# A change to a kernel

A Trainium2 kernel in raw Bass. Each change is traced through the code before it is run; then its result is given, and at the end why.

## The inputs

From the reference program:

~~~python
kernel_name = 'mk_conv_seq_d4_conv_nchw256_r4_854a8d'
~~~

The reference program's inputs, by name, type and shape:

~~~text
x: float32 [8, 64, 32, 32]
L0_conv_ln1_scale: float32 [64]
L0_conv_ln1_bias: float32 [64]
L0_conv_w_qkv: float32 [64, 192]
L0_conv_b_qkv: float32 [192]
L0_conv_w_proj: float32 [64, 64]
L0_conv_b_proj: float32 [64]
L0_conv_rel_bias_table: float32 [225, 8]
L0_conv_ln2_scale: float32 [64]
L0_conv_ln2_bias: float32 [64]
L0_conv_w_mlp1: float32 [64, 256]
L0_conv_b_mlp1: float32 [256]
L0_conv_w_mlp2: float32 [256, 64]
L0_conv_b_mlp2: float32 [64]
L1_conv_bias: float32 [64]
L1_conv_up_filter: float32 [12, 12]
L1_conv_down_filter: float32 [12, 12]
L2_conv_W_in: float32 [8, 32]
L2_conv_W_x: float32 [16, 33]
L2_conv_W_dt: float32 [1, 16]
L2_conv_b_dt: float32 [16]
L2_conv_A_logs: float32 [16, 16]
L2_conv_Ds: float32 [16]
L2_conv_W_out: float32 [16, 8]
L2_conv_gn_w: float32 [64]
L2_conv_gn_b: float32 [64]
L3_conv_ln_w: float32 [64]
L3_conv_ln_b: float32 [64]
L3_conv_skip_scale: float32 [1]
L3_conv_proj_w: float32 [64, 64]
L3_conv_proj_b: float32 [64]
L3_conv_in_w: float32 [64, 16]
L3_conv_conv_w: float32 [32, 1, 4]
L3_conv_conv_b: float32 [32]
L3_conv_xproj_w: float32 [36, 32]
L3_conv_dt_w: float32 [32, 4]
L3_conv_dt_b: float32 [32]
L3_conv_A_log: float32 [32, 16]
L3_conv_Dp: float32 [32]
L3_conv_out_w: float32 [16, 32]
L3_conv_fc1_w: float32 [256, 64]
L3_conv_fc1_b: float32 [256]
L3_conv_fc2_w: float32 [64, 256]
L3_conv_fc2_b: float32 [64]
~~~

## The kernel

This version passes the check below. Parts that the changes do not touch are left out, as marked.

~~~python
from contextlib import ExitStack
import numpy as np
import concourse.bass as bass
from concourse import mybir
F32 = mybir.dt.float32
F32R = mybir.dt.float32r
ALU = mybir.AluOpType
ACT = mybir.ActivationFunctionType
AX = mybir.AxisListType
ds = bass.ds
B, C, H, W = 8, 64, 32, 32
P = 128
# ... lines 13 to 49 left out
def wait(eng, sem, value):
    if isinstance(value, int) and value <= 0:
        return
    eng.wait_ge(sem, value)
def live(p, n):
    return not isinstance(p, int) or 0 <= p < n
# ... lines 56 to 183 left out
class Scope:
    def __init__(self, nc, ctx):
        self.nc, self.ctx = nc, ctx
    def sb(self, name, shape, dt=F32):
        return self.ctx.enter_context(self.nc.sbuf_tensor(name, shape, dt))
    def banks(self, name, n, shape=(P, N), dt=F32):
        return [self.ctx.enter_context(self.nc.psum_tensor(f"{name}{k}", list(shape), dt)) for k in range(n)]
    def sem(self, name):
        return self.nc.alloc_semaphore(name=name)
def reserve(nc, ctx, groups, tag=""):
    m = Scope(nc, ctx)
    found, tiles = {}, {}
    for group in groups:
        at, width = layout(CONST[group])
        t, loaded = m.sb(f"k_{group}{tag}", [P, width]), m.sem(f"k_{group}{tag}_in")
# ... lines 199 to 209 left out
def layernorm(nc, consts, tag, src, dst, scale_name, bias_name, arrived=None, shared=None):
    with ExitStack() as ctx:
# ... lines 212 to 216 left out
        centered, squared, var_done, logged, rstd_done, norm_done, out_done = (
            m.sem(tag + x) for x in ("centered", "squared", "var", "logged", "rstd", "norm", "out"))
# ... lines 219 to 251 left out
        def _(dve):
            dve.wait_ge(const_in, 16)
            for n in range(CHUNKS):
                dve.wait_ge(rstd_done, n + 1)
                dve.wait_ge(squared, n + 1)
                dve.tensor_tensor(normed[:, n % 2], center[n % DEEP][:], rstd[:, n % DEEP],
                                  ALU.mult).then_inc(norm_done, 1)
                dve.wait_ge(norm_done, n + 1)
                dve.tensor_scalar(dst[:, n * N:(n + 1) * N], normed[:, n % 2], c[scale_name], c[bias_name],
                                  ALU.mult, ALU.add).then_inc(out_done, 1)
# ... lines 262 to 266 left out
def attention(nc, consts, rel, rel_in, xn, x):
    with ExitStack() as ctx:
# ... lines 269 to 284 left out
        bias_done, zeroed, bq_done = (m.sem("a_" + x) for x in ("bias", "zeroed", "bq"))
        win_done, qk_done, v_done, q_out, k_out, v_out, y_done, x_done, mix_done = (
            m.sem("a_" + x) for x in ("win", "qk", "v", "qout", "kout", "vout", "y", "x", "mix"))
        keys_done, s_done, added, top_done, shifted, exp_done, inv_done, scaled_done, t_done, t_out, o_done = (
            m.sem("a_" + x) for x in ("keys", "s", "added", "top", "shifted", "exp", "inv", "scaled", "t", "tout", "o"))
        R = WROW
        LAG_Q, LAG_V, LAG_K, LAG_S, LAG_E, LAG_T, LAG_TO, LAG_O, LAG_N, LAG_M, LAG_Y = 1, 3, 3, 4, 5, 6, 6, 7, 9, 10, 11
# ... lines 292 to 413 left out
        def _(dve):
            dve.wait_ge(const_in, 16)
            dve.tensor_scalar(bq_scaled[:], c["bq"], float(HD) ** -0.5, None, ALU.mult).then_inc(bq_done, 1)
# ... lines 417 to 419 left out
            def body(s, u):
                p = s - LAG_V
                if u % R == LAG_V and live(p, PAIRS):
# ... lines 423 to 427 left out
                    for k2 in range(2):
                        dve.tensor_tensor(vals[:, par, :, 2 * k2:2 * k2 + 2],
                                          v[:, :, None, 32 * k2:32 * k2 + 32].to_broadcast([P, R * HALVES, 2, 32]),
                                          mask[:, None].to_broadcast([P, R * HALVES, 2, 32]),
                                          ALU.mult).then_inc(v_out, R // 2)
                p = s - LAG_S
                if live(p, PAIRS):
# ... lines 435 to 438 left out
                    dve.tensor_tensor(logit[:, b].rearrange("p a b -> p (a b)"), ps_s[b][:],
                                      bias[:].rearrange("p a b -> p (a b)"), ALU.add).then_inc(added, 1)
# ... lines 441 to 443 left out
                if (u - LAG_N) % R == R - 1 and live(p, PAIRS):
# ... lines 445 to 450 left out
                    dve.tensor_tensor(scaled[:], ps_o[par][:, 0:ROWCOLS], inv[:], ALU.mult).then_inc(scaled_done, R)
                p = s - LAG_Y
                if (u - LAG_Y) % R == R - 1 and live(p, PAIRS):
# ... lines 454 to 456 left out
                    dve.scalar_tensor_tensor(out=x[:, cols], in0=ps_o[par][:, 0:ROWCOLS], scalar=c["bp"], in1=x[:, cols],
                                             op0=ALU.add, op1=ALU.add).then_inc(x_done, R)
            skewed(dve, PAIRS, UN, PEEL, body)
        @block.gpsimd
        def _(pool):
            pool.memset(qs[:], 0.0).then_inc(zeroed, 1)
            pool.wait_ge(const_in, 16)
            def body(s, u):
                p = s - LAG_K
                if live(p, PAIRS):
# ... lines 467 to 469 left out
                    pool.tensor_tensor(keys[:, b],
                                       ks[:, par, None, w * WIN:(w + 1) * WIN].to_broadcast([P, HEADS, WIN]),
                                       c["kmask"][:, :, None].to_broadcast([P, HEADS, WIN]),
                                       ALU.mult).then_inc(keys_done, 1)
# ... lines 474 to 480 left out
def antialiased(nc, consts, x, xt, selr, ysel):
    with ExitStack() as ctx:
# ... lines 483 to 492 left out
        band_hi, band_lo, tp_done, pos_hi, tp_out, act_hi = (
            m.sem("f_" + t) for t in ("bandhi", "bandlo", "tp", "poshi", "tpout", "acthi"))
        up_done, lin_done, rect_done, clamped, act_done, acc_done, tile_done, back_done, x_done, tok_done, xt_done, split_done = (
            m.sem("f_" + t) for t in ("up", "lin", "rect", "clamped", "act", "acc", "tile", "back", "x", "tok", "xt", "split"))
        copied = m.sem("f_copied")
# ... lines 498 to 502 left out
        def _(pe):
# ... lines 504 to 530 left out
            def back(t):
# ... lines 532 to 546 left out
            for j in range(UPB + LAG + 2):
# ... lines 548 to 552 left out
                if rest == 0 and 0 <= t < TILES:
                    back(t)
# ... lines 555 to 593 left out
        def _(dve):
# ... lines 595 to 607 left out
            for j in range(UPB):
                dve.wait_ge(lin_done, j + 1)
                dve.scalar_tensor_tensor(out=rect[:, j % 2], in0=lin[:, j % 2], scalar=SLOPE, in1=lin[:, j % 2],
                                         op0=ALU.mult, op1=ALU.max).then_inc(rect_done, 1)
# ... lines 612 to 630 left out
            for t in range((UPB - 1 - KM - LAG - 2) // BLK + 1, TILES):
                put(t)
        @block.gpsimd
        def _(pool):
            for way in range(2):
                pool.wait_ge(band_hi, way + 1)
                pool.tensor_tensor(band_parts[:, way, 1], bands[way], band_parts[:, way, 0].bitcast(F32),
                                   ALU.subtract).then_inc(band_lo, 1)
STEPS = 64
UNROLL, PEEL = 8, 8
def prepare_a(m, tag, c, blocks_of_a):
    low, grown, neg = (m.sb(tag + t, [P, blocks_of_a]) for t in ("alow", "agrown", "aneg"))
    low_done, grown_done, neg_done = (m.sem(tag + t) for t in ("alowd", "agrownd", "anegd"))
    def on_vector(dve):
        dve.tensor_scalar(low[:], c["alog"], AMAX, None, ALU.min).then_inc(low_done, 1)
        dve.wait_ge(grown_done, 1)
        dve.tensor_scalar(neg[:], grown[:], -1.0, None, ALU.mult).then_inc(neg_done, 1)
    def on_scalar(act):
        act.wait_ge(low_done, 1)
        act.activation(grown[:], low[:], ACT.Exp).then_inc(grown_done, 1)
        act.wait_ge(neg_done, 1)
    return neg, on_vector, on_scalar
UNITS = 128
UNROLL2, PEEL2 = 16, 16
def skewed2(eng, body):
    for s in range(PEEL2):
        body(s, s)
    with eng.Fori(0, (UNITS - PEEL2) // UNROLL2) as r:
        for u in range(UNROLL2):
            body(r * UNROLL2 + (PEEL2 + u), u)
    for s in range(UNITS, UNITS + PEEL2):
        body(s, s % UNROLL2)
def scan2(nc, consts, x, xt, y, selr, ysel):
    with ExitStack() as ctx:
        m = Scope(nc, ctx)
        c, const_in = consts["l2"]
        NPX, PX = 2 * N // TOK, N // TOK
        wdt, bdt2, wskip = m.sb("s_wdtb", [P, P]), m.sb("s_bdt2", [P, 1]), m.sb("s_wskip", [P, HALVES, P])
        xp = m.sb("s_xp", [P, N])
        delta, du = m.sb("s_delta", [P, N]), m.sb("s_du", [P, N])
        ex, one, ln = (m.sb("s_" + t, [P, N]) for t in ("ex", "one", "ln"))
        negid = m.sb("s_negid", [P, P], F32R)
        parts_b, parts_c, parts_d, parts_u = (m.sb("s_parts" + t, [P, 2, 2, N], F32R) for t in "bcdu")
        fore, aft = m.sb("s_fore", [P, 2, NPX, TOK]), m.sb("s_aft", [P, 2, NPX, TOK])
        ahead, back = (m.sb("s_" + t, [P, 4, 2 * N]) for t in ("ahead", "back"))
        prod = m.sb("s_prod", [P, 2, 2 * N])
        bs, cs = m.sb("s_bs", [P, 2, 2, N]), m.sb("s_cs", [P, 4, 2, N])
        ps_d, ps_u = m.banks("s_pd", 1, (P, 2 * N))[0], m.banks("s_pu", 2, (P, 2 * N))
        ps_m, ps_y = (m.banks("s_p" + t, 1)[0] for t in "my")
        ready, zeroed = (m.sem("s_" + t) for t in ("ready", "zeroed"))
        xp_ps, xp_done, dt_ps, b_ps, c_ps, away_done, relu_done, ex_done, one_done, ln_done, grown_done, off_done, \
            log_done, delta_done, du_done, b_rest, c_rest = (m.sem("s_" + t) for t in (
                "xpps", "xpd", "dtps", "bps", "cps", "awayd", "relud", "exd", "oned", "lnd", "grownd", "offd",
                "logd", "deltad", "dud", "brest", "crest"))
        hi_d, hi_u, hi_b, hi_c, lo_d, lo_u, lo_b, lo_c = (
            m.sem("s_" + t) for t in ("hid", "hiu", "hib", "hic", "lod", "lou", "lob", "loc"))
        d_ps, fore_done, aft_done, u_rep, fed, ahead_done, back_done, prod_done, b_rep, b_copied, c_rep, \
            c_copied, y_part, y_done = (m.sem("s_" + t) for t in (
                "dps", "fored", "aftd", "urep", "fed", "aheadd", "backd", "prodd", "brepd", "bcop",
                "crepd", "ccop", "ypart", "ydone"))
# ... lines 691 to 702 stand in the diff
            def spread(banks, sels, images, parts):
                for part in range(2):
                    for bank, sel, image in zip(banks, sels, images):
                        rows = slice(image // 4 * 64, image // 4 * 64 + 64)
                        mm = pe.matmul(bank, selr[rows, sel * P:(sel + 1) * P], parts[rows, part], start=(part == 0),
                                       stop=(part == 1), tile_position=(image // 4 * 64, 0))
                return mm
            pe.matmul(ps_m[:], c["wxp"][:, 0:P], xt[:, 0:N], start=True, stop=True).then_inc(xp_ps, 8)
            pe.wait_ge(ready, 5)
            pe.wait_ge(xp_done, 8)
            pe.matmul(early_dt, wdt[:], xp[:], start=True, stop=True).then_inc(dt_ps, 8)
            pe.matmul(early_b, c["wb"], xp[:], start=True, stop=True).then_inc(b_ps, 8)
            pe.matmul(ps_y[:], c["wc"], xp[:], start=True, stop=True).then_inc(c_ps, 8)
            pe.wait_ge(hi_b, 8)
            pe.matmul(early_b, negid[:], parts_b[:, 0, 0], start=False, stop=True,
                      skip_group_check=True).then_inc(b_rest, 8)
            def body(s, u):
                k, par, gi = u % 8, u // 8, s - u % 8
                if isinstance(s, int) and s < 7:
                    return
                p, v = s - LAG_D, u - LAG_D
                def inputs():
                    half, j, g = place(v)
                    if v % 8 == 0:
                        pe.wait_ge(lo_u, p + 8)
                    wait(pe, back_done, p - 1)
                    bank = ps_u[v % 2]
                    spread((bank[:, 0:N], bank[:, N:2 * N]), (2 * j + g, 2 * j + 8 + g), (j, j + 4),
                           parts_u[:, half]).then_inc(u_rep, 1)
                if live(p, UNITS) and not (isinstance(s, int) and s == 8):
                    inputs()
                if k in (3, 4) and live(s, UNITS):
                    pe.wait_ge((hi_b, hi_c)[k - 3], gi + 8)
                    pe.matmul(ps_m[:], negid[:], (parts_b, parts_c)[k - 3][:, par, 0], start=False, stop=True,
                              skip_group_check=True).then_inc((b_rest, c_rest)[k - 3], 8)
                if live(p, UNITS):
                    if v % 8 == 0:
                        pe.wait_ge(lo_d, p + 8)
                    wait(pe, fore_done, p)
                    wait(pe, aft_done, p)
                    half, j, g = place(v)
                    spread((ps_d[:, 0:N], ps_d[:, N:2 * N]), (2 * j + g, 2 * j + 8 + g), (j, j + 4),
                           parts_d[:, half]).then_inc(d_ps, 1)
                if isinstance(s, int) and s == 8:
                    inputs()
                    pe.wait_ge(hi_c, 8)
                    pe.matmul(ps_y[:], negid[:], parts_c[:, 0, 0], start=False, stop=True,
                              skip_group_check=True).then_inc(c_rest, 8)
                q, w = s - LAG_B, u - LAG_B
                def states(i):
                    half, j, second = place(w)
                    bank = ps_m[:]
                    if w % 8 == second and i == 0:
                        pe.wait_ge((lo_b, lo_c)[second], q - second + 8)
                    if isinstance(q, int) and q == 0 and i == 1:
                        bank = early_dt
                        pe.wait_ge(relu_done, 8)
                    elif i == 1:
                        pe.wait_ge((b_copied, c_copied)[second], q - second + 1)
                    else:
                        if 1 <= k <= 4 and live(s, UNITS):
                            pe.wait_ge((xp_done, relu_done, lo_b, lo_c)[k - 1], gi + 8)
                        if second:
                            pe.wait_ge(b_copied, q + 1)
# ... lines 767 to 776 left out
                if live(o, UNITS):
                    _, j, g = place(u - LAG_Y)
                    if (u - LAG_Y) % 8 == 0:
                        wait(pe, y_done, o)
                        off = 8 * o if isinstance(o, int) else o * 8
# ... lines 782 to 785 left out
                    if isinstance(o, int) and o == UNITS - 1:
# ... lines 787 to 800 left out
                if k < 4 and live(s, UNITS):
                    if live(q, UNITS):
                        if w % 2:
                            pe.wait_ge(c_copied, q + 1)
                        else:
                            pe.wait_ge(b_copied, q + 2)
# ... lines 807 to 813 left out
                        pe.wait_ge(relu_done, gi + 8)
                        pe.matmul(ps_m[:], c["wb"], xp[:], start=True, stop=True).then_inc(b_ps, 8)
                    if k == 3:
                        pe.wait_ge(lo_b, gi + 8)
                        pe.matmul(ps_m[:], c["wc"], xp[:], start=True, stop=True).then_inc(c_ps, 8)
            skewed2(pe, body)
        @block.scalar
        def _(act):
            act.preload_act_table_set("natural_log_exp_and_others")
            act.wait_ge(xp_ps, 8)
            act.activation(xp[:].rearrange("p (n t) -> p n t", t=TOK),
                           ps_m[:].rearrange("p (t n) -> p n t", t=TOK), ACT.Copy).then_inc(xp_done, 8)
            act.wait_ge(dt_ps, 8)
            act.activation(ex[:], early_dt, ACT.Abs, bias=bdt2[:, 0:1]).then_inc(away_done, 8)
            act.activation(delta[:], early_dt, ACT.Relu, bias=bdt2[:, 0:1]).then_inc(relu_done, 8)
            act.wait_ge(away_done, 8)
            act.activation(ex[:], ex[:], ACT.Exp, scale=-1.0).then_inc(ex_done, 8)
            a_on_scalar(act)
            act.wait_ge(ex_done, 8)
            act.activation(one[:], ex[:], ACT.Copy, bias=1.0).then_inc(one_done, 8)
            act.wait_ge(one_done, 8)
            act.activation(ln[:], one[:], ACT.Ln).then_inc(ln_done, 8)
            act.wait_ge(ln_done, 8)
            act.activation(one[:], one[:], ACT.Copy, bias=-1.0).then_inc(grown_done, 8)
            act.wait_ge(b_ps, 8)
            act.activation(parts_b[:, 0, 0], early_b, ACT.Copy).then_inc(hi_b, 8)
            act.wait_ge(b_rest, 8)
            act.activation(parts_b[:, 0, 1], early_b, ACT.Copy).then_inc(lo_b, 8)
            act.wait_ge(delta_done, 8)
            act.activation(parts_d[:, 0, 0], delta[:], ACT.Copy).then_inc(hi_d, 8)
            def body(s, u):
                k, par, gi = u % 8, u // 8, s - u % 8
                if isinstance(s, int) and s < 7:
                    return
                def high_u():
                    act.wait_ge(du_done, gi + 8)
                    wait(act, u_rep, gi - 8)
                    act.activation(parts_u[:, par, 0], du[:], ACT.Copy).then_inc(hi_u, 8)
                o = s - LAG_E
                if (u - LAG_E) % 8 == 7 and live(o, UNITS):
                    act.wait_ge(y_part, o + 1)
                    off = (o - 7) * 8
                    act.activation(y[:].rearrange("p h (b n) -> p b h n", n=HW)[:, :, :, ds(off, PX)],
                                   ps_y[:].rearrange("p (b h n) -> p b h n", h=HALVES, n=PX),
                                   ACT.Copy).then_inc(y_done, 8)
                p, v = s - LAG_D, u - LAG_D
                q, w = s - LAG_B, u - LAG_B
                rates = ps_d[:].rearrange("p (n t) -> p n t", t=TOK)
                def states(i):
                    second, buf = w % 2, w % (4 + 4 * (w % 2)) // 2
                    if live(q, UNITS):
                        act.wait_ge((b_rep, c_rep)[second], q - second + i + 1)
                        if second:
                            wait(act, prod_done, q - 7)
                        else:
                            wait(act, fed, q - 2)
                        bank = early_dt if isinstance(q, int) and q == 0 and i == 1 else ps_m[:]
                        act.activation((bs, cs)[second][:, buf, i], bank,
                                       ACT.Copy).then_inc((b_copied, c_copied)[second], 1)
                if k in (3, 4) and live(s, UNITS):
# ... lines 874 to 879 stand in the diff
                    wait(act, ahead_done, p - 1)
                    act.activation(fore[:, b, :, 1:], rates[:, :, 1:], ACT.Exp,
                                   scale=aneg[:, g:g + 1]).then_inc(fore_done, 1)
                if isinstance(s, int) and s == 8:
                    act.wait_ge(c_ps, 8)
                    act.activation(parts_c[:, 0, 0], ps_y[:], ACT.Copy).then_inc(hi_c, 8)
                    act.wait_ge(c_rest, 8)
                    act.activation(parts_c[:, 0, 1], ps_y[:], ACT.Copy).then_inc(lo_c, 8)
                states(0)
                if live(p, UNITS):
                    wait(act, back_done, p - 1)
                    act.activation(aft[:, b, :, :TOK - 1], rates[:, :, :TOK - 1], ACT.Exp,
                                   scale=aneg[:, g:g + 1]).then_inc(aft_done, 1)
                if isinstance(s, int) and s == 7:
                    high_u()
                states(1)
                if not live(s, UNITS) or (isinstance(s, int) and s < 8):
                    return
                if k == 0:
                    act.wait_ge(xp_ps, gi + 8)
                    wait(act, c_ps, gi)
                    wait(act, du_done, gi)
                    act.activation(xp[:].rearrange("p (n t) -> p n t", t=TOK),
                                   ps_m[:].rearrange("p (t n) -> p n t", t=TOK), ACT.Copy).then_inc(xp_done, 8)
                if k == 1:
                    act.wait_ge(dt_ps, gi + 8)
                    wait(act, delta_done, gi)
                    act.activation(ex[:], ps_m[:], ACT.Abs, bias=bdt2[:, 0:1]).then_inc(away_done, 8)
                    wait(act, du_done, gi)
                    wait(act, hi_d, gi)
                    wait(act, lo_d, gi)
                    act.activation(delta[:], ps_m[:], ACT.Relu, bias=bdt2[:, 0:1]).then_inc(relu_done, 8)
                    act.wait_ge(away_done, gi + 8)
                    act.activation(ex[:], ex[:], ACT.Exp, scale=-1.0).then_inc(ex_done, 8)
                if k == 2:
                    act.wait_ge(b_ps, gi + 8)
                    wait(act, b_rep, gi - 8)
                    act.activation(parts_b[:, par, 0], ps_m[:], ACT.Copy).then_inc(hi_b, 8)
                    act.wait_ge(ex_done, gi + 8)
                    act.activation(one[:], ex[:], ACT.Copy, bias=1.0).then_inc(one_done, 8)
                if k == 3:
                    act.wait_ge(c_ps, gi + 8)
                    wait(act, c_rep, gi - 8)
                    act.activation(parts_c[:, par, 0], ps_m[:], ACT.Copy).then_inc(hi_c, 8)
                    act.wait_ge(one_done, gi + 8)
                    act.activation(ln[:], one[:], ACT.Ln).then_inc(ln_done, 8)
                    act.wait_ge(ln_done, gi + 8)
                    act.activation(one[:], one[:], ACT.Copy, bias=-1.0).then_inc(grown_done, 8)
                if k == 5:
                    act.wait_ge(delta_done, gi + 8)
                    wait(act, d_ps, gi - 8)
                    act.activation(parts_d[:, par, 0], delta[:], ACT.Copy).then_inc(hi_d, 8)
                if k == 6:
                    high_u()
            skewed2(act, body)
        @block.vector
        def _(dve):
            dve.wait_ge(const_in, 16)
            dve.tensor_scalar(wdt[:], c["wdt"], c["wx0"], None, ALU.mult).then_inc(ready, 1)
            dve.tensor_scalar(bdt2[:], c["bdt"], 2.0, None, ALU.mult).then_inc(ready, 1)
            for h in range(HALVES):
                dve.scalar_tensor_tensor(out=wskip[:, h], in0=c["wxp"][:, h * P:(h + 1) * P], scalar=2.0,
                                         in1=c["dskrow"], op0=ALU.mult, op1=ALU.mult).then_inc(ready, 1)
            dve.tensor_copy(negid[:], c["negid"]).then_inc(ready, 1)
            a_on_vector(dve)
            dve.wait_ge(zeroed, 2)
            def body(s, u):
# ... lines 947 to 965 stand in the diff
                if isinstance(p, int) and p == UNITS - 1:
                    dve.wait_ge(ahead_done, UNITS)
                    dve.wait_ge(back_done, UNITS)
                    dve.tensor_tensor(ahead[:, v % 4], ahead[:, v % 4], back[:, v % 4], ALU.add).then_inc(last_sum, 1)
                    dve.wait_ge(last_sum, 1)
                    dve.wait_ge(c_copied, UNITS)
                    dve.wait_ge(y_part, UNITS - 2)
                    dve.tensor_tensor(prod[:, 1], ahead[:, v % 4], cs[:, v % 8 // 2].rearrange("p i n -> p (i n)"),
                                      ALU.mult).then_inc(last_done, 1)
                if not (isinstance(s, int) and s < 8):
                    return
                if s == 4:
                    dve.wait_ge(grown_done, 8)
                    dve.tensor_tensor(ex[:], ex[:], one[:], ALU.subtract).then_inc(off_done, 8)
                    dve.wait_ge(off_done, 8)
                    dve.wait_ge(ln_done, 8)
                    dve.tensor_tensor(ex[:], ln[:], ex[:], ALU.add).then_inc(log_done, 8)
                    dve.wait_ge(log_done, 8)
                    dve.wait_ge(relu_done, 8)
                    dve.tensor_tensor(delta[:], delta[:], ex[:], ALU.add).then_inc(delta_done, 8)
                if s == 5:
                    dve.wait_ge(delta_done, 8)
                    dve.wait_ge(xp_done, 8)
                    dve.tensor_tensor(du[:], delta[:], xp[:], ALU.mult).then_inc(du_done, 8)
                if s == 6:
                    dve.wait_ge(hi_d, 8)
                    dve.tensor_tensor(parts_d[:, 0, 1], delta[:], parts_d[:, 0, 0].bitcast(F32),
                                      ALU.subtract).then_inc(lo_d, 8)
                if s == 7:
                    dve.wait_ge(hi_u, 8)
                    dve.tensor_tensor(parts_u[:, 0, 1], du[:], parts_u[:, 0, 0].bitcast(F32),
                                      ALU.subtract).then_inc(lo_u, 8)
# ... lines 998 to 1003 stand in the diff
                k, par, gi = u % 8, u // 8, s - u % 8
                first = isinstance(s, int) and s < 8
                p, v = s - LAG_P, u - LAG_P
                f, z = s - LAG_S, u - LAG_S
# ... lines 1008 to 1013 stand in the diff
                        pool.wait_ge(c_copied, p + 2)
                    wait(pool, y_part, p - 1)
# ... lines 1016 to 1023 stand in the diff
                    pool.wait_ge(off_done, gi + 8)
                    pool.wait_ge(ln_done, gi + 8)
                    pool.tensor_tensor(ex[:], ln[:], ex[:], ALU.add).then_inc(log_done, 8)
                    pool.wait_ge(log_done, gi + 8)
                    pool.wait_ge(relu_done, gi + 8)
                    pool.tensor_tensor(delta[:], delta[:], ex[:], ALU.add).then_inc(delta_done, 8)
                if k == 5 and live(s, UNITS) and not first:
                    pool.wait_ge(delta_done, gi + 8)
                    pool.wait_ge(xp_done, gi + 8)
                    wait(pool, hi_u, gi)
                    wait(pool, lo_u, gi)
                    pool.tensor_tensor(du[:], delta[:], xp[:], ALU.mult).then_inc(du_done, 8)
                if k == 6 and live(s, UNITS) and not first:
                    pool.wait_ge(hi_d, gi + 8)
                    wait(pool, d_ps, gi - 8)
                    pool.tensor_tensor(parts_d[:, par, 1], delta[:], parts_d[:, par, 0].bitcast(F32),
                                       ALU.subtract).then_inc(lo_d, 8)
                if k == 7 and live(s, UNITS) and not first:
                    pool.wait_ge(hi_u, gi + 8)
                    wait(pool, u_rep, gi - 8)
                    pool.tensor_tensor(parts_u[:, par, 1], du[:], parts_u[:, par, 0].bitcast(F32),
                                       ALU.subtract).then_inc(lo_u, 8)
            skewed2(pool, body)
def gated(nc, consts, tag, group, src, y, func, dst, sums=None):
    with ExitStack() as ctx:
        m = Scope(nc, ctx)
        c, const_in = consts[group]
        gate, gated_y = m.sb(tag + "gate", [P, 4, N]), m.sb(tag + "gy", [P, 2, HALVES, N])
        ps_z, ps_o = m.banks(tag + "psz", 4), m.banks(tag + "pso", 2)
        z_done, gate_done, gy_done, o_done, dst_done = (
            m.sem(tag + t) for t in ("zd", "gated", "gyd", "od", "dstd"))
        block = ctx.enter_context(nc.Block())
        units = [(n, h) for n in range(CHUNKS) for h in range(HALVES)]
        @block.tensor
        def _(pe):
            pe.wait_ge(const_in, 16)
            for k in range(CHUNKS + 1):
                if k < CHUNKS:
                    wait(pe, gate_done, 2 * k - 2)
                    for h in range(HALVES):
                        rows = slice(h * C, (h + 1) * C)
                        mm = pe.matmul(ps_z[2 * k % 4 + h][:], c["wz"][rows, h * P:(h + 1) * P],
                                       src[rows, k * N:(k + 1) * N], start=True, stop=True, tile_position=(h * C, 0))
                    mm.then_inc(z_done, 2)
                if k >= 1:
                    n = k - 1
                    pe.wait_ge(gy_done, 2 * k)
                    wait(pe, dst_done, n - 1)
                    for h in range(HALVES):
                        mm = pe.matmul(ps_o[n % 2][h * C:(h + 1) * C], c["wo"], gated_y[:, n % 2, h], start=True,
                                       stop=True, tile_position=(0, h * C))
                    mm.then_inc(o_done, 1)
        @block.scalar
        def _(act):
            for k in range(len(units)):
                act.wait_ge(z_done, k + 1)
                wait(act, gy_done, k - 3)
                act.activation(gate[:, k % 4], ps_z[k % 4][:], func).then_inc(gate_done, 1)
        @block.vector
        def _(dve):
            dve.wait_ge(const_in, 16)
            def finish(n):
                dve.wait_ge(o_done, n + 1)
                cols = slice(n * N, (n + 1) * N)
                if sums is None:
                    dve.scalar_tensor_tensor(out=dst[:, cols], in0=src[:, cols], scalar=c["skip"],
                                             in1=ps_o[n % 2][:], op0=ALU.mult, op1=ALU.add).then_inc(dst_done, 1)
                else:
                    dve.tensor_scalar(dst[:, cols], ps_o[n % 2][:], 1.0, 0.0, ALU.mult, ALU.add,
                                      accum_out=sums[:, n:n + 1]).then_inc(dst_done, 1)
            for k, (n, h) in enumerate(units):
                dve.wait_ge(gate_done, k + 1)
                wait(dve, o_done, n - 1)
                dve.tensor_tensor(gated_y[:, n % 2, h], y[:, h, n * N:(n + 1) * N], gate[:, k % 4],
                                  ALU.mult).then_inc(gy_done, 1)
# ... lines 1099 to 1101 left out
def normed_mlp(nc, consts, tag, group, src, xn, scale_name, bias_name, x, mixed=None, out=None):
    with ExitStack() as ctx:
# ... lines 1104 to 1115 left out
        centered, squared, var_done, logged, rstd_done, norm_done, out_done = (
            m.sem(tag + t) for t in ("centered", "squared", "var", "logged", "rstd", "norm", "out"))
        proj_done, mixed_done, resid_done = (m.sem(tag + t) for t in ("proj", "mixed", "resid"))
        hid_done, gelu_done, tot_done, bias_done, res_done, stored, w1_hi, w1_lo, hi_done, lo_done = (
            m.sem(tag + t) for t in ("hid", "gelu", "tot", "bias", "res", "stored", "w1hi", "w1lo", "hi", "lo"))
        w2 = c["w2"].rearrange("p (k n) -> p k n", n=C)
        fed = mixed_done if project else out_done
# ... lines 1123 to 1185 left out
        def _(act):
# ... lines 1187 to 1189 left out
            def high(n):
                act.wait_ge(fed, n + 1)
# ... lines 1192 to 1219 left out
        def _(dve):
# ... lines 1221 to 1223 left out
            dve.tensor_tensor(bias[:], c["b2"], c["l1b"], ALU.add).then_inc(bias_done, 1)
# ... lines 1225 to 1229 left out
            def mix(n):
                cols = slice(n * N, (n + 1) * N)
                dve.wait_ge(proj_done, n + 1)
                dve.scalar_tensor_tensor(out=mixed[:, cols], in0=ps_proj[n % 2][:], scalar=c["pjb"], in1=x[:, cols],
                                         op0=ALU.add, op1=ALU.add).then_inc(mixed_done, 1)
            for n in range(CHUNKS):
# ... lines 1236 to 1239 left out
                dve.tensor_tensor(normed[:, n % 2], center[n % 4][:], rstd[:, n % 2], ALU.mult).then_inc(norm_done, 1)
                dve.wait_ge(norm_done, n + 1)
                dve.tensor_scalar(xn[:, n * N:(n + 1) * N], normed[:, n % 2], ln[scale_name], ln[bias_name],
                                  ALU.mult, ALU.add).then_inc(out_done, 1)
# ... lines 1244 to 1250 left out
            for n in range(CHUNKS + 1):
                if n + 1 < CHUNKS:
                    low(n + 1)
                if n >= 1:
# ... lines 1255 to 1259 left out
                    dve.scalar_tensor_tensor(out=x[:, cols], in0=total[j % 2][:], scalar=bias[:, 0:1],
                                             in1=x[:, cols], op0=ALU.add, op1=ALU.add).then_inc(res_done, 1)
        @block.gpsimd
        def _(pool):
            if project:
                for n in range(CHUNKS):
                    cols = slice(n * N, (n + 1) * N)
                    pool.wait_ge(mixed_done, n + 1)
                    pool.tensor_tensor(x[:, cols], mixed[:, cols], x[:, cols], ALU.add).then_inc(resid_done, 1)
def normed_convolve3(nc, consts, src, sums, x, xn, xc):
    with ExitStack() as ctx:
# ... lines 1271 to 1285 left out
        total_done, mean_ps, mean_done, square_done, var_ps, g_logged, g_rstd_done, gain_done, shift_done, \
            offset_done, scaled_done, scaled_late, x_done = (m.sem("g_" + t) for t in (
                "totald", "meanps", "meand", "squared", "varps", "logged", "rstdd", "gaind", "shiftd",
                "offsetd", "scaledd", "scaledl", "xd"))
        centered, squared, var_done, logged, rstd_done, norm_done, out_done = (
            m.sem("c_" + t) for t in ("centered", "squared", "var", "logged", "rstd", "norm", "out"))
        folded_done, w_hi, w_lo, zeroed, hi_done, lo_done, conv_done, silu_done = (
            m.sem("c_" + t) for t in ("foldedd", "whi", "wlo", "zeroed", "hi", "lo", "convd", "silud"))
# ... lines 1294 to 1298 left out
        def _(pe):
# ... lines 1300 to 1318 left out
            for u, (n, h) in enumerate(units):
# ... lines 1320 to 1324 left out
                for back in range(taps):
                    for part in range(2):
                        mm = pe.matmul(banks[u % 4][:], w[:, part, taps - 1 - back],
                                       parts[:, h, bl, at - back:at - back + N], start=(back == 0 and part == 0),
                                       stop=(back == taps - 1 and part == 1))
# ... lines 1330 to 1376 left out
        def _(dve):
            pairs = sums.rearrange("p (b k) -> p k b", k=HW // N)
            dve.tensor_tensor(total[:], pairs[:, 0], pairs[:, 1], ALU.add).then_inc(total_done, 1)
            dve.wait_ge(mean_ps, 1)
            dve.tensor_scalar(means[:], ps_m, -1.0 / HW, None, ALU.mult).then_inc(mean_done, 1)
            dve.wait_ge(const_in, 16)
            for k in range(taps):
                dve.tensor_tensor(folded[:, k], c["wxi"], c["convw"][:, k * P:(k + 1) * P],
                                  ALU.mult).then_inc(folded_done, 1)
# ... lines 1386 to 1388 left out
            dve.tensor_scalar(gain[:], g_rstd[:], g["gnw"], None, ALU.mult).then_inc(gain_done, 1)
            dve.wait_ge(mean_done, 1)
            dve.wait_ge(gain_done, 1)
            dve.tensor_tensor(shift[:], means[:], gain[:], ALU.mult).then_inc(shift_done, 1)
            dve.wait_ge(shift_done, 1)
            dve.tensor_scalar(offset[:], shift[:], g["gnb"], None, ALU.add).then_inc(offset_done, 1)
            def add(bl):
                if bl < 2:
                    dve.wait_ge(scaled_done, bl + 1)
                else:
                    dve.wait_ge(scaled_late, bl - 1)
                cols = slice(bl * HW, (bl + 1) * HW)
                dve.tensor_tensor(x[:, cols], x[:, cols], scaled[:, bl], ALU.add).then_inc(x_done, 1)
# ... lines 1402 to 1406 left out
            add(0)
            add(1)
# ... lines 1409 to 1411 left out
            for n in range(CHUNKS):
# ... lines 1413 to 1417 left out
                dve.tensor_tensor(normed[:, n % 2], center[n % 4][:], rstd[:, n % 2], ALU.mult).then_inc(norm_done, 1)
                dve.wait_ge(norm_done, n + 1)
                dve.tensor_scalar(xn[:, n * N:(n + 1) * N], normed[:, n % 2], ln["lnw"], ln["lnb"],
                                  ALU.mult, ALU.add).then_inc(out_done, 1)
                if n in (1, 2):
                    add(n + 1)
# ... lines 1424 to 1426 left out
        def _(pool):
# ... lines 1428 to 1430 left out
            for bl in range(2, BL):
                pool.tensor_scalar(scaled[:, bl], src[:, bl * HW:(bl + 1) * HW], gain[:, bl:bl + 1],
                                   offset[:, bl:bl + 1], ALU.mult, ALU.add).then_inc(scaled_late, 1)
# ... lines 1434 to 1442 left out
def scan3(nc, consts, xc, selr, ysel):
    with ExitStack() as ctx:
# ... lines 1445 to 1450 left out
        bs, cs = (m.sb("r_" + t, [P, 2, 2, 2 * N]) for t in ("bs", "cs"))
        ps_d, ps_u = m.banks("r_pd", 1, (P, 2 * N))[0], m.banks("r_pu", 2, (P, 2 * N))
        ps_m, ps_y = (m.banks("r_p" + t, 1)[0] for t in "my")
        w_ps, w_done, ready, last_done, y_late = (m.sem("r_" + t) for t in ("wps", "wd", "ready", "lastd", "ylate"))
        dt_ps, bc_ps, bc_rest, away_done, relu_done, ex_done, one_done, ln_done, grown_done, off_done, log_done, \
            delta_done, du_done = (m.sem("r_" + t) for t in (
                "dtps", "bcps", "bcrest", "awayd", "relud", "exd", "oned", "lnd", "grownd", "offd", "logd", "deltad",
                "dud"))
        hi_d, hi_u, hi_bc, lo_d, lo_u, lo_bc = (m.sem("r_" + t) for t in ("hid", "hiu", "hibc", "lod", "lou", "lobc"))
        d_ps, decayed, u_rep, fed, scanned, multiplied, s_rep, s_copied, y_part, y_done = (
            m.sem("r_" + t) for t in ("dps", "decayed", "urep", "fed", "scanned", "mult", "srep", "scop", "ypart",
                                      "ydone"))
        aneg, a_on_vector, a_on_scalar = prepare_a(m, "r_", c, 4)
        LAG_B, LAG_E, LAG_D, LAG_A, LAG_P, LAG_Y, LAG_V = 12, 16, 17, 18, 19, 20, 21
        EARLY = 16
        SLOTS = [0], [1], [2, 3], [4], [], [], [5, 6], [7]
        early = (ps_m[:], ps_y[:]), (ps_u[1][:, 0:N], ps_u[1][:, N:2 * N])
# ... lines 1468 to 1472 left out
        def scratch(s):
            if isinstance(s, int) and 8 <= s < EARLY:
                return state[:, 2, 0:N], state[:, 2, N:2 * N], state[:, 3, 0:N], state[:, 3, N:2 * N], decay[:, 3, 0:N]
            return delta[:], du[:], ex[:], one[:], ln[:]
        def columns(first, width):
            if isinstance(first, int):
# ... lines 1479 to 1481 left out
        def _(pe):
# ... lines 1483 to 1493 left out
            def body(s, u):
                k, par, gi = u % 8, u // 16, s - u % 8
                if isinstance(s, int) and s < LAG_B:
                    return
                p, e = s - LAG_D, s - LAG_E
                jobs = []
                if live(p, UNITS):
                    half, _, q, g = cells(u - LAG_D)
                    if (u - LAG_D) % 16 == 0:
                        pe.wait_ge(lo_u, p + 16)
                    wait(pe, scanned, p - 1)
                    jobs.append((ps_u[(u - LAG_D) % 2], parts_u[:, half], q, g, u_rep))
# ... lines 1506 to 1520 left out
                if k == 2 and live(s, UNITS) and not (isinstance(s, int) and s < EARLY):
# ... lines 1522 to 1526 left out
                for slot in SLOTS[(u - LAG_B) % 8] if live(begun, UNITS) else ():
# ... lines 1528 to 1534 left out
                    if isinstance(w, int) and w < 8:
# ... lines 1536 to 1548 left out
                if k < 2 and live(s, UNITS) and not (isinstance(s, int) and s < EARLY):
# ... lines 1550 to 1557 left out
                if z % 2 == 1 and live(o, UNITS):
# ... lines 1559 to 1561 left out
                    if isinstance(o, int) and o == UNITS - 1:
# ... lines 1563 to 1579 left out
        def _(act):
# ... lines 1581 to 1617 left out
            def body(s, u):
                if isinstance(s, int) and s < LAG_B:
                    return
                if isinstance(s, int) and s == 14:
# ... lines 1622 to 1630 left out
                if k == 2 and live(s, UNITS) and not (isinstance(s, int) and s < EARLY):
# ... lines 1632 to 1636 left out
                for slot in SLOTS[(u - LAG_B) % 8] if live(begun, UNITS) else ():
# ... lines 1638 to 1641 left out
                    wait(act, (fed, multiplied)[which], w - slot - 8)
                    bank = (ps_m, ps_y)[w % 2] if isinstance(w, int) and w < 8 else ps_m
                    act.activation((bs, cs)[which][:, phase, qi, chunk * N:(chunk + 1) * N], bank[:],
                                   ACT.Copy).then_inc(s_copied, 1)
                o, z = s - LAG_V, (u - LAG_V) % UNROLL3
                if z % 8 == 7 and live(o, UNITS):
                    phase = z % 16 // 8
                    act.wait_ge(y_part, o + 1)
                    last = isinstance(o, int) and o == UNITS - 1
# ... lines 1651 to 1656 left out
                if not live(s, UNITS) or (isinstance(s, int) and s < EARLY):
# ... lines 1658 to 1680 left out
                if k == 6:
                    act.wait_ge(du_done, gi + 8)
                    wait(act, u_rep, gm - 16)
# ... lines 1684 to 1686 left out
        def _(dve):
            dve.wait_ge(const_in, 16)
            dve.tensor_scalar(place[:].rearrange("p a b -> p (a b)"), c["place"], c["dp"], None,
                              ALU.mult).then_inc(ready, 1)
            dve.tensor_copy(negid[:], c["negid"]).then_inc(ready, 1)
            a_on_vector(dve)
            def body(s, u):
                p, v = s - LAG_A, u - LAG_A
                if live(p, UNITS):
                    _, phase, q, _ = cells(v)
                    dve.wait_ge(u_rep, p + 1)
                    if v % 8 < 2:
                        dve.wait_ge(s_copied, p + 2 + v % 8)
                    feed = ps_u[v % 2]
                    dve.tensor_tensor(feed[:], feed[:], bs[:, phase, q // 2], ALU.mult).then_inc(fed, 1)
                    dve.wait_ge(fed, p + 1)
                    dve.wait_ge(decayed, p + 1)
                    wait(dve, y_part, p - 3)
                    dve.tensor_tensor_scan(state[:, v % 4], decay[:, v % 4], feed[:], 0.0, ALU.mult,
                                           ALU.add).then_inc(scanned, 1)
                if isinstance(p, int) and p == UNITS - 1:
                    dve.wait_ge(scanned, UNITS)
                    dve.tensor_tensor(state[:, v % 4], state[:, v % 4], cs[:, phase, q // 2], ALU.mult).then_inc(last_done, 1)
# ... lines 1710 to 1713 left out
                if not (isinstance(s, int) and s < EARLY):
# ... lines 1715 to 1717 left out
                if k == 3:
# ... lines 1719 to 1722 left out
                    dve.tensor_tensor(ex, ln, ex, ALU.add).then_inc(log_done, 8)
                    dve.wait_ge(log_done, gi + 8)
                    dve.wait_ge(relu_done, gi + 8)
                    dve.tensor_tensor(delta, delta, ex, ALU.add).then_inc(delta_done, 8)
                if k == 4:
                    dve.wait_ge(delta_done, gi + 8)
                    dve.tensor_tensor(du, delta, xc[:, columns(gi, N)], ALU.mult).then_inc(du_done, 8)
# ... lines 1730 to 1739 left out
        def _(pool):
            def body(s, u):
# ... lines 1742 to 1744 left out
                if live(p, UNITS - 1):
# ... lines 1746 to 1749 left out
                    pool.tensor_tensor(state[:, v % 4], state[:, v % 4], cs[:, phase, q // 2],
                                       ALU.mult).then_inc(multiplied, 1)
                if not live(s, UNITS) or (isinstance(s, int) and s < EARLY):
                    return
                if k == 3:
# ... lines 1755 to 1758 left out
                    pool.tensor_tensor(ex[:], ln[:], ex[:], ALU.add).then_inc(log_done, 8)
                    pool.wait_ge(log_done, gi + 8)
                    pool.wait_ge(relu_done, gi + 8)
                    pool.tensor_tensor(delta[:], delta[:], ex[:], ALU.add).then_inc(delta_done, 8)
                if k == 4:
# ... lines 1764 to 1766 left out
                    pool.tensor_tensor(du[:], delta[:], xc[:, columns(gi, N)], ALU.mult).then_inc(du_done, 8)
# ... lines 1768 to 1772 left out
                if k == 7:
                    pool.wait_ge(hi_u, gi + 8)
                    wait(pool, u_rep, gm - 16)
# ... lines 1776 to 1795 left out
def program(nc, dram, out):
    with ExitStack() as kept:
# ... lines 1798 to 1800 left out
        arrived, rel_in = [m.sem(f"x_in{bl}") for bl in range(BL)], m.sem("rel_in")
# ... lines 1802 to 1853 left out
~~~

## The check

Each version is built for the chip and then run in the instruction-level simulator with its race detector on. The run must end, and the outputs must be finite and agree with the reference within bounds. A version can fail by a data race, a semaphore race, a deadlock, NaN or inf, wrong values, a read of memory that it has not written, or a refusal by the build. The simulator fills memory that was never written with NaN and refuses most reads of bytes that still belong to an earlier tile.

## Change 1, to the kernel above

~~~diff
--- before.py
+++ after.py
@@ -691,12 +691,18 @@
         early_dt, early_b = ps_u[1][:, 0:N], ps_u[1][:, N:2 * N]
         last_sum, last_done = m.sem("s_lasts"), m.sem("s_lastd")
         summed = [m.sem("s_summed" + t) for t in "01"]
+        u_copied, pool_fed = m.sem("s_ucop"), m.sem("s_poolfed")
+        tick = m.sb("s_tick", [P, 1])
         aneg, a_on_vector, a_on_scalar = prepare_a(m, "s_", c, 2)
         LAG_B, LAG_D, LAG_A, LAG_S, LAG_P, LAG_Y, LAG_E = 7, 8, 9, 10, 12, 13, 14
         block = ctx.enter_context(nc.Block())
         def place(u):
             u %= UNROLL2
             return u // 8, (0, 2, 1, 3)[u % 8 // 2], u % 2
+        def by_pool(p, v):
+            return v % 8 in (0, 2) and live(p, UNITS) and not (isinstance(p, int) and p < 2)
+        def pooled(p, v):
+            return p + v % 8
         @block.tensor
         def _(pe):
             pe.wait_ge(const_in, 16)
@@ -874,6 +880,10 @@
                     act.wait_ge((b_rest, c_rest)[k - 3], gi + 8)
                     act.activation((parts_b, parts_c)[k - 3][:, par, 1], ps_m[:],
                                    ACT.Copy).then_inc((lo_b, lo_c)[k - 3], 8)
+                if by_pool(p, v):
+                    act.wait_ge(u_rep, p + 1)
+                    wait(act, summed[0], 8 * p - 16)
+                    act.activation(back[:, v % 4], ps_u[0][:], ACT.Copy).then_inc(u_copied, 4)
                 if live(p, UNITS):
                     b, g = v % 2, place(v)[2]
                     act.wait_ge(d_ps, p + 1)
@@ -947,19 +957,24 @@
                 p, v = s - LAG_A, u - LAG_A
                 if live(p, UNITS):
                     b, buf = v % 2, v % 4 // 2
-                    dve.wait_ge(u_rep, p + 1)
-                    if v % 2 == 0:
-                        dve.wait_ge(b_copied, p + 2)
-                    feed = ps_u[b]
-                    dve.tensor_tensor(feed[:], feed[:], bs[:, buf].rearrange("p i n -> p (i n)"),
-                                      ALU.mult).then_inc(fed, 1)
-                if live(p, UNITS):
                     f, a = fore[:, b].rearrange("p n t -> p (n t)"), aft[:, b].rearrange("p n t -> p (n t)")
-                    dve.wait_ge(fed, p + 1)
+                    if by_pool(p, v):
+                        feed = back[:, v % 4]
+                        dve.wait_ge(pool_fed, pooled(p, v))
+                    else:
+                        dve.wait_ge(u_rep, p + 1)
+                        if v % 2 == 0 or v % 8 in (1, 3):
+                            dve.wait_ge(b_copied, p - v % 2 + 2)
+                        feed = ps_u[b]
+                        dve.tensor_tensor(feed[:], feed[:], bs[:, buf].rearrange("p i n -> p (i n)"),
+                                          ALU.mult).then_inc(fed, 2 if by_pool(p - 1, v - 1) else 1)
+                        dve.wait_ge(fed, p + 1)
                     dve.wait_ge(fore_done, p + 1)
                     wait(dve, prod_done, p - 3)
                     dve.tensor_tensor_scan(ahead[:, v % 4], f, feed[:], 0.0, ALU.mult, ALU.add).then_inc(ahead_done, 1)
                     dve.wait_ge(aft_done, p + 1)
+                    if by_pool(p, v):
+                        dve.wait_ge(ahead_done, p + 1)
                     wait(dve, summed[b], 8 * (p - b) - 16)
                     dve.tensor_tensor_scan(back[:, v % 4, ::-1], a[:, ::-1], feed[:, ::-1], 0.0, ALU.mult,
                                            ALU.add).then_inc(back_done, 1)
@@ -998,6 +1013,7 @@
             skewed2(dve, body)
         @block.gpsimd
         def _(pool):
+            pool.memset(tick[:], 0.0)
             pool.memset(fore[:, :, :, 0:1], 0.0).then_inc(zeroed, 1)
             pool.memset(aft[:, :, :, TOK - 1:TOK], 0.0).then_inc(zeroed, 1)
             def body(s, u):
@@ -1008,6 +1024,19 @@
                 if live(f, UNITS - 1):
                     pool.wait_ge(ahead_done, f + 1)
                     pool.wait_ge(back_done, f + 1)
+                n, w = s - LAG_D, u - LAG_D
+                feeds = by_pool(n, w)
+                def add():
+                    pool.dma_start(ahead[:, z % 4], back[:, z % 4], accum_op=ALU.add).then_inc(summed[z % 2], 16)
+                if feeds:
+                    if live(f, UNITS - 1):
+                        wait(pool, summed[0], 8 * f)
+                        pool.tensor_tensor(tick[:], tick[:], tick[:], ALU.mult)
+                        add()
+                    pool.wait_ge(b_copied, n + 2)
+                    pool.wait_ge(u_copied, pooled(n, w))
+                    pool.tensor_tensor(back[:, w % 4], back[:, w % 4], bs[:, w % 4 // 2].rearrange("p i n -> p (i n)"),
+                                       ALU.mult).then_inc(pool_fed, 4)
                 if live(p, UNITS - 1):
                     b, buf = v % 2, v % 8 // 2
                     if v % 2 == 0:
@@ -1016,8 +1045,8 @@
                     pool.wait_ge(summed[b], 8 * (p - b) + 16)
                     pool.tensor_tensor(prod[:, b], ahead[:, v % 4], cs[:, buf].rearrange("p i n -> p (i n)"),
                                        ALU.mult).then_inc(prod_done, 1)
-                if live(f, UNITS - 1):
-                    pool.dma_start(ahead[:, z % 4], back[:, z % 4], accum_op=ALU.add).then_inc(summed[z % 2], 16)
+                if live(f, UNITS - 1) and not feeds:
+                    add()
                 if k == 4 and live(s, UNITS) and not first:
                     pool.wait_ge(grown_done, gi + 8)
                     pool.tensor_tensor(ex[:], ex[:], one[:], ALU.subtract).then_inc(off_done, 8)
~~~

### Trace

1. Hunks in order.
   - Setup: new semaphores `u_copied` and `pool_fed`, a [P,1] fp32 `tick`, and helpers `by_pool` and `pooled`.
   - ACT: for `by_pool` units, copies `ps_u[0]` into `back[:, v % 4]`, `u_copied` +4, after `u_rep` and `summed[0]`.
   - DVE: `by_pool` units skip the multiply and scan from `back` after `pool_fed`. Other units keep the multiply, with `fed` +1 or +2, and the `b_copied` waits change. An `ahead_done` wait is added before the in-place back scan.
   - Pool: `tick` memset. In feeding steps there is a `summed[0]` wait, a `tick` multiply, an earlier accumulate DMA, then `back *= bs` with `pool_fed` +4. In other steps the DMA stays after `prod`.

2. Which units move? `v % 8 in (0, 2)` and not p < 2. v and p agree modulo 8 on every engine, since UNROLL2 = PEEL2 = 16. The units are 2, 8, 10, 16, 18, ..., 120, 122. In the rolled loop p = s-8 ≥ 8, so a register p never needs the p < 2 test. All have even v, hence `ps_u[0]`.

3. Does `pooled` match the counts? Increments of 4 give 4, 8, 12, 16, 20 for units 2, 8, 10, 16, 18. `p + v % 8` gives 2+2=4, 8+0=8, 10+2=12, 16, 20. The last is 122+2=124, the 31st unit: 31·4=124. Both semaphores agree.

4. Does `fed` still reach p+1?
   - Units 0 and 1 give 1 and 2. At p=1, `by_pool(0, 0)` is false, so +1.
   - Unit 2 adds none; unit 3 adds 2, giving 4, and its wait is 4. Unit 4 gives 5.
   - Unit 8 adds none to 8; unit 9 makes 10 and waits 10. Unit 11 makes 12.
   - ACT waits `fed, q - 2` for even q, so the last unit needed, q-3, is odd and supplies any skipped count. If q-4 was pooled, DVE passed its `pool_fed` wait before issuing q-3's multiply. The pool's read of `bs` therefore precedes ACT's overwrite.

5. ACT's write of `back[:, v % 4]`: who used the slot last? Unit p-4's back scan wrote it and its DMA reads it. Even units leave `summed[0]` at 8p+16, so p-4 gives 8p-16, exactly the wait. Unit 2 waits 0, which is skipped; slot 2 is fresh. Unit 8 waits 48: DMAs of units 0, 2, 4. The DMA follows `back_done`, so the scan is covered as well.

6. Could a later DMA help meet that value early? A DMA's +1 per engine makes shared counts dangerous with two in flight, as the Trainium skill's DMA page says. Unit f's DMA in a feeding step follows `wait(pool, summed[0], 8 * f)`: f=6 waits 48, f=8 waits 64, the full totals before it. In other even steps `prod` for f-2 waits `8 * (p - b) + 16` = 8f before the DMA: f=2 waits 16. One DMA per parity is in flight. Closed.

7. PSUM: ACT reads `ps_u[0]` after `u_rep ≥ p+1`. PE reuses it at p+2 after `back_done ≥ p+1`, which follows `pool_fed`, which follows `u_copied`. At p+1 PE writes the other tensor. DVE no longer reads `ps_u[0]` for these units, so dropping its `u_rep` wait loses nothing. An fp32 ACT Copy out of PSUM is legal, and `ps_d` is already read at this width. The pool itself touches only SBUF.

8. Pool multiply: it waits `b_copied, n + 2`, the total after both halves of even unit n. `w % 4 // 2` is the buffer ACT used. In place, same index in and out. DVE's odd successor waits `p - 1 + 2` = p+1, the same pair (unit 3 waits 4, unit 9 waits 10). Even direct units still wait p+2.

9. DVE scans: forward reads `back` and writes `ahead`; backward then overwrites `back`. Is the read finished? `dve.wait_ge(ahead_done, p + 1)` stands between. The backward scan reads and writes the same reversed addresses, each element consumed before its own place is written. Both SBUF inputs start at partition 0, so the quadrant hazard does not arise. The `ahead` slot is still guarded by `prod_done ≥ p-3`.

10. `tick` has no semaphore: does it race with itself? The memset is followed on Pool by the memsets incrementing `zeroed`. DVE waits `zeroed` 2 before the first scan, and Pool's first `tick` multiply (s=10) comes after `ahead_done ≥ 1`. Its successor at n=8 waits `back_done ≥ 7`, past unit 2, which needed unit 2's `pool_fed`, issued after that `tick`. From n=8 to n=10, `back_done ≥ 9` includes unit 8, whose `pool_fed` follows its `tick`. The chain holds provided a Pool increment covers earlier Pool instructions. The skill's PSUM page calls the GpSimd queue strict FIFO. Each core also reads only its own partitions here, so the cross-core warning does not bite. No NaN arises: 0·0.

11. Early DMA: `ahead_done ≥ f+1` and `back_done ≥ f+1` precede it. It writes slot f%4, while the following `prod` reads slot (f-2)%4 and feeding writes `back` slot (f+2)%4. All are distinct from the DMA's slot. `prod` keeps its own `summed[b]` wait.

12. Is there a cycle? Take Pool at s=18, n=10. It needs unit 8's scans (DVE s=17), which need `pool_fed` 8 from Pool s=16. It needs `b_copied` 12 from ACT s=17, whose `fed` wait is 8, met by DVE s=16 (unit 7). It needs `u_copied` 12 from ACT s=18, which needs `u_rep` 11 from PE s=18, itself needing `back_done` 9 from DVE s=17. ACT's `summed[0]` 64 needs unit 6's DMA, Pool s=16. DVE s=17 needs `prod_done` 5, unit 4, Pool s=16. All point backward, or PE to ACT to Pool inside s=18. PE issues `inputs()` before `d_ps`, so ACT asking for `u_rep` first is no inversion. At s=16 PE needs `lo_u` 16 from Pool s=15, which needs `hi_u` from ACT s=14. At the first pooled step, s=10, PE's `back_done` 1 comes from DVE s=9. At the last, s=130, n=122, the pattern is the same.

13. Register arithmetic: `8 * f` and `8 * p - 16` have the form of the already present `8 * (p - b) - 16`. `z` and `f` are bound before `add`. `tick` adds 4 bytes of data per partition. The total of hardware semaphores and the full SBUF sum cannot be formed, since allocations are left out. PE lines 767 to 776 and 782 to 813 are partly left out.

14. Weighing: no printed line leaves a fault. The riskiest access is ACT's write into `back[:, v % 4]`, closed by `wait(act, summed[0], 8 * p - 16)` with the serialising `wait(pool, summed[0], 8 * f)`. Residual doubt lies in `tick`'s indirect ordering and in unseen resource totals. The forecast is that the version passes.

Verdict before the run: it passes the check (chance of passing: 80 in 100).

### Result

The version passed the check. It also gave the right result on a Trainium2 chip.

## Why change 1 passed

A near version failed with a semaphore race:

~~~text
SemaphoreRace: Activation (I-5099) waits for semaphore $154 s_summed0 >= 48, which can be met by Pool (I-5976) (incremented it to 48) and also by Pool (I-5999) (incremented it to 64): on hardware the wait may pass after either.
~~~

From that version to this one:

~~~diff
--- before.py
+++ after.py
@@ -1031,4 +1031,5 @@
                 if feeds:
                     if live(f, UNITS - 1):
+                        wait(pool, summed[0], 8 * f)
                         pool.tensor_tensor(tick[:], tick[:], tick[:], ALU.mult)
                         add()
~~~

The fragile place is the accumulate DMA that feeding steps issue before the `prod` block. In an ordinary even step, `prod`'s `pool.wait_ge(summed[b], 8 * (p - b) + 16)` stands before `add()`. With p = f-2 this is 8f, the full total of every earlier even unit. A feeding step puts `add()` ahead of that wait.

At s=16, f=6 and n=8. `wait(pool, summed[0], 8 * f)` holds unit 6's DMA until 48, when the DMAs of units 0, 2 and 4 have finished. ACT's `wait(act, summed[0], 8 * p - 16)` for unit 8 also asks for 48, so the increments towards 64 cannot help meet it.

The near version differs only by lacking that Pool line. Its message names exactly this threshold: `s_summed0 >= 48`, met by an increment to 48 or by one to 64. The two Pool instructions are therefore very likely the DMAs of units 4 and 6.

The rule comes from the message and from the Trainium skill's DMA page: a DMA's 16 increments arrive separately, so two DMAs in flight on one semaphore can fill a wait before the earlier one has landed. ACT would then overwrite `back[:, 0]`, which unit 4's DMA may still be reading.

The trace in hindsight. The forecast was right. Step 6 decided it: "f=6 waits 48" is the missing line of the near version, and step 5 gives ACT's matching wait of 48.

Step 2, "In the rolled loop p = s-8 ≥ 8", is false for DVE, where `p, v = s - LAG_A, u - LAG_A` gives p = s-9 ≥ 7. `by_pool(p - 1, v - 1)` then sees at least 6, so the conclusion stands.

Step 7, "`ps_d` is already read at this width", is false: ACT reads `rates[:, :, 1:]` and `rates[:, :, :TOK - 1]`, each one column per TOK short, while the new Copy reads all 2N.

The pass settles the doubts of steps 13 and 14 on resource totals and, for the checker, on `tick`. The right chip result is one observation and does not prove `tick`'s ordering. Step 12's cycle check relies partly on PE lines left out.

To carry over. When a DMA is moved ahead of a wait on the semaphore it increments, check every engine's waits on that semaphore that do not count it: the DMA must still be ordered after the wait itself, or after the increments that the wait counts.
